# A change to a kernel

A Trainium2 kernel in raw Bass. Each change is traced through the code before it is run; then its result is given, and at the end why.

## The inputs

From the reference program:

~~~python
kernel_name = 'mk_adaln_d2_jaxref_r8_429ca6'
~~~

The reference program's inputs, by name, type and shape:

~~~text
L0_attn_x: float32 [32, 256, 128]
L0_attn_w_q: float32 [128, 128]
L0_attn_w_k: float32 [128, 128]
L0_attn_w_v: float32 [128, 128]
L0_attn_g_q: float32 [8]
L0_attn_g_k: float32 [8]
L0_attn_w_o: float32 [128, 128]
L0_attn_b_o: float32 [128]
L0_attn_gamma: float32 [128]
L0_attn_beta: float32 [128]
L0_ffn_controller: float32 [128, 32, 4]
L0_ffn_f1: float32 [128, 32, 4, 32]
L0_ffn_bias: float32 [32, 4, 32]
L0_ffn_f2: float32 [32, 4, 32, 128]
L0_c: float32 [32, 128]
L0_wmod: float32 [128, 768]
L1_attn_Wq: float32 [128, 128]
L1_attn_bq: float32 [128]
L1_attn_Wk: float32 [128, 128]
L1_attn_bk: float32 [128]
L1_attn_Wv: float32 [128, 128]
L1_attn_bv: float32 [128]
L1_attn_Wo: float32 [128, 128]
L1_attn_bo: float32 [128]
L1_ffn_w1_w: float32 [512, 128]
L1_ffn_w1_s: float32 [512]
L1_ffn_w2_w: float32 [512, 128]
L1_ffn_w2_s: float32 [512]
L1_ffn_h1_w: float32 [512, 512]
L1_ffn_h1_s: float32 [512]
L1_ffn_h2_w: float32 [512, 512]
L1_ffn_h2_s: float32 [512]
L1_ffn_w3_w: float32 [128, 512]
L1_ffn_w3_s: float32 [128]
L1_c: float32 [32, 128]
L1_wmod: float32 [128, 768]
~~~

## The kernel

This version passes the check below. Parts that the changes do not touch are left out, as marked.

~~~python
from contextlib import ExitStack
import numpy as np
import concourse.bass as bass
from concourse import mybir
F32 = mybir.dt.float32
F32R = mybir.dt.float32r
F16 = mybir.dt.float16
BF16 = mybir.dt.bfloat16
I32 = mybir.dt.int32
ALU = mybir.AluOpType
ACT = mybir.ActivationFunctionType
AX = mybir.AxisListType
P = 128
B = 32
T = 256
D = 128
TT = T // P
H = 16
# ... lines 19 to 28 left out
NORM_FLOOR = 1e-24
SPLIT_SCALE = 64.0
COLLAPSE, SHARPNESS = 0.27, 15.0
RSQRT_MAGIC = float(0x5F3759DF)
RSQRT_STEPS = 9
RSQRT_LEAD = 0.375
# ... lines 35 to 40 left out
def wait(eng, sem, n):
    if isinstance(n, int) and n <= 0:
        return
    eng.wait_ge(sem, n)
def keep_busy(nc, dst, ident16, n):
    for _ in range(n):
# ... lines 47 to 56 left out
    def sem(name):
        return dram["semaphores"].enter_context(nc.semaphore("s1_" + name))
    def sb(name, shape, dt=F32):
        return ctx.enter_context(nc.sbuf_tensor("s1_" + name, shape, dt))
    modcol, ident, wqk, bqk, small = (sbuf[k] for k in ("modcol", "ident", "wqk1", "bqk1", "small_scores"))
    squared, most, moved, step = map(sem, ("squared", "most", "moved", "step"))
    mod2, mod2max = sb("mod2", [P, 2, B]), sb("mod2max", [P, 2])
    w2, ones, b2 = sb("w2", [P, 2 * D]), sb("ones", [P, 1]), sb("b2", [1, 2 * D])
    terms, whead, bhead, h2 = sb("terms", [1, 2]), sb("whead", [1, 2 * H]), sb("bhead", [1, 2 * H]), sb("h2", [1, 4])
# ... lines 66 to 100 left out
    def sem(name):
        return dram["semaphores"].enter_context(nc.semaphore(name))
# ... lines 103 to 118 left out
    modcol = sbuf["modcol"]
# ... lines 120 to 140 left out
        def _(act):
            act.wait_ge(cond_loaded, 32)
            nc.scalar.activation(cond_tanh[:, :, :], cond[:, :, :], ACT.Tanh, scale=0.5).then_inc(tanh_ready, 1)
# ... lines 144 to 158 left out
        def _(pool):
            for what, value in dram["fills"]:
                last = nc.gpsimd.memset(what, value)
# ... lines 162 to 205 left out
    def sem(name):
        s = ctx.enter_context(nc.semaphore("a0_" + name))
        numbers.append(s.num)
        return s
    def sb(name, shape, dt=F32):
        return ctx.enter_context(nc.sbuf_tensor("a0_" + name, shape, dt))
    X, ident, ident16 = sbuf["X"], sbuf["ident"], sbuf["ident16"]
    vpad, probs = sbuf["vpad"], sbuf["probs"]
    wqk, wv, wo, gammacol, betacol, gqk = (sbuf[k] for k in ("wqk0", "wv0", "wo0", "gamma", "beta", "gqk"))
    minus_half, eps, biases = sbuf["minus_half"], sbuf["eps"], sbuf["biases"]
# ... lines 216 to 224 left out
    xhat, scaled, h, xn = (sb(n, [P, TT, D]) for n in ("xhat", "scaled", "h", "xn"))
# ... lines 226 to 235 left out
    unread = sb("unread", [P, 1])
# ... lines 237 to 244 left out
    stats1_done, moments1_done, vareps1_done, rstd1_done, xhat_done = map(sem, ("stats1", "moments1", "vareps1", "rstd1", "xhat"))
    scaled_done, h_done = sem("scaled"), sem("h")
    stats2_done, moments2_done, vareps2_done, rstd2_done, xn_done = map(sem, ("stats2", "moments2", "vareps2", "rstd2", "xn"))
    turned, hT_done, xnT_done, qk_psum, vl_psum = map(sem, ("turned", "hT", "xnT", "qk_psum", "vl_psum"))
    squares_done, norm2_done, newton, qkn_done, logits_done = map(sem, ("squares", "norm2", "newton", "qkn", "logits"))
    gate_in_done, gate_tanh_done, gates_done, values_done = map(sem, ("gate_in", "gate_tanh", "gates", "values"))
    hi_done, lo_done, stacks_done, qT_done, kT_done = map(sem, ("hi", "lo", "stacks", "qT", "kT"))
# ... lines 252 to 259 left out
    def tile(b, t):
        return X[:, bass.ds(b * TT + t, 1), :] if not isinstance(b, int) else X[:, b * TT + t:b * TT + t + 1, :]
# ... lines 262 to 304 left out
            def turn(n):
                pe.wait_ge(h_done, n + 1)
                pe.wait_ge(xn_done, n + 1)
                wait(pe, qT_done, n - 1)
                for i, src in enumerate((h, xn)):
                    for t in range(TT):
                        last = nc.tensor.transpose(PT[:, (i * TT + t) * P:(i * TT + t + 1) * P], src[:, t, :], ident[:, :])
                last.then_inc(turned, 1)
# ... lines 313 to 691 left out
        def _(pool):
            pool.sem_clear(range(min(numbers), max(numbers) + 1))
# ... lines 694 to 696 left out
CB_ = 8
NCHUNK = B // CB_
# ... lines 699 to 702 left out
HB = 4
def experts_0(nc, ctx, dram, sbuf, psum):
    def sem(name):
        return dram["semaphores"].enter_context(nc.semaphore("e_" + name))
    def sb(name, shape, dt=F32):
        return ctx.enter_context(nc.sbuf_tensor("e_" + name, shape, dt))
    X, ident, minus_half, eps = (sbuf[k] for k in ("X", "ident", "minus_half", "eps"))
# ... lines 710 to 712 left out
    stats, moments = sb("stats", [P, TT, 6]), sb("moments", [P, TT, 2])
    vareps, rstd = sb("vareps", [P, TT]), sb("rstd", [P, TT])
# ... lines 715 to 721 left out
    relued = [sb(f"relued{i}", [P, EB, CG]) for i in range(ROUNDS)]
# ... lines 723 to 728 stand in the diff
    bank = [psum[:, 512 * i:512 * (i + 1)] for i in range(8)]
    B_HT, B_TAKEN = bank[0][:, 0:T], bank[0][:, T:2 * T]
    B_SCORE, B_OUT = bank[1][:, 0:T], bank[1][:, T:2 * T]
# ... lines 732 to 734 left out
    stats_done, moments_done, vareps_done, rstd_done, centred_done, h_done = map(
        sem, ("stats", "moments", "vareps", "rstd", "centred", "h"))
    turned, turned_done, logits_psum, best_done, takenT_done = map(
        sem, ("turned", "turned_done", "logits_psum", "best", "takenT"))
# ... lines 739 to 762 left out
    with nc.Block() as block:
        @block.sync
        def _(sp):
            def load(n):
                wait(sp, mod_loaded, 16 * n)
                wait(sp, h_done, n - HB + 1)
                sp.dma_start(mod_norm[n % HB][:, :, :], rows_of(n, ROW_CB0, 2)).then_inc(mod_loaded, 16)
            def load_gates(m):
# ... lines 771 to 776 stand in the diff
            for n in range(HB, B):
# ... lines 778 to 783 stand in the diff
        def _(pe):
            def turn(i):
# ... lines 786 to 886 left out
            for i in range(STEPS):
# ... lines 888 to 899 left out
                    second_matrices(i, m, 2 * (s - 2))
# ... lines 901 to 906 stand in the diff
# ... lines 907 to 930 left out
        def _(act):
# ... lines 932 to 948 left out
            def relu(m, r):
# ... lines 950 to 955 stand in the diff
# ... lines 956 to 963 left out
                if s in (2, 3):
                    results_out(act, nc.scalar.copy, given_act, m, 2 * (s - 2) + 1, 2)
                if front(i - 1):
# ... lines 967 to 972 stand in the diff
                wait(pool, moments_done, n + 1)
                nc.gpsimd.tensor_tensor(vareps[:, :], moments[:, :, 1], eps[:, 0:TT], ALU.add).then_inc(vareps_done, 1)
                wait(pool, vareps_done, n + 1)
                wait(pool, h_done, n)
                nc.gpsimd.tensor_tensor(rstd[:, :], vareps[:, :], minus_half[:, 0:TT], ALU.pow).then_inc(rstd_done, 1)
# ... lines 978 to 983 stand in the diff
# ... lines 984 to 987 left out
                if s in QUARTERS:
# ... lines 989 to 994 stand in the diff
                wait(dve, moments_done, n)
                for t in range(TT):
                    last = nc.vector.bn_stats(stats[:, t, :], X[:, n * TT + t, :])
                last.then_inc(stats_done, 1)
# ... lines 999 to 1049 left out
            for i in range(STEPS):
# ... lines 1051 to 1068 left out
                if s in (2, 3):
# ... lines 1070 to 1078 stand in the diff
            sbuf["a1"][key] = dram["semaphores"].enter_context(nc.semaphore("a1_" + name))
        return sbuf["a1"][key]
    def sb(name, shape, dt=F32):
        if name not in sbuf["a1"]:
            sbuf["a1"][name] = ctx.enter_context(nc.sbuf_tensor("a1_" + name, shape, dt))
        return sbuf["a1"][name]
    X, ident, minus_half, eps, modcol = (sbuf[k] for k in ("X", "ident", "minus_half", "eps", "modcol"))
    vpad, wqk, wv, wo, bqk, bv, rope = (sbuf[k] for k in ("vpad1", "wqk1", "wv1", "wo1", "bqk1", "bv1", "rope"))
    mod_gate = [sb(f"mod_gate{i}", [P, 2, D]) for i in range(2)]
    stats, moments, vareps, rstd = sb("stats", [P, TT, 6]), sb("moments", [P, TT, 2]), sb("vareps", [P, TT]), sb("rstd", [P, TT])
    xhat, hT = sb("xhat", [P, TT, D]), [sb(f"hT{i}", [P, T]) for i in range(2)]
# ... lines 1090 to 1097 left out
    delta, unread = sb("delta", [P, TT, D]), sb("unread", [P, 1])
# ... lines 1099 to 1104 left out
    stats_done, moments_done, vareps_done, rstd_done, xhat_done = map(sem, ("stats", "moments", "vareps", "rstd", "xhat"))
    turned, hT_done, qk_psum, qk_done, v_psum, values_done = map(sem, ("turned", "hT", "qk_psum", "qk", "v_psum", "values"))
    by_cos_done, rope_products, rope_done, hi_done, stacks_done = map(sem, ("by_cos", "rope_products", "rope", "hi", "stacks"))
# ... lines 1108 to 1116 left out
    def tile(b, t):
        return X[:, bass.ds(b * TT + t, 1), :] if not isinstance(b, int) else X[:, b * TT + t:b * TT + t + 1, :]
# ... lines 1119 to 1127 left out
    if with_max:
# ... lines 1129 to 1132 left out
        max_psum, rowmax_done, max_hi, max_lo, max_turned, maxT_done, sel_loaded, sel_done = map(
# ... lines 1134 to 1140 stand in the diff
            sp.dma_start(mod_gate[p][:, :, :], gate_rows(n)).then_inc(mod_gate_loaded[p], 16)
# ... lines 1142 to 1150 left out
    def tensor(pe):
        def turn(n):
            pe.wait_ge(xhat_done, n + 1)
            wait(pe, values_done, n - 1)
            for t in range(TT):
                last = nc.tensor.transpose(PT[:, t * P:(t + 1) * P], xhat[:, t, :], ident[:, :])
            last.then_inc(turned, 1)
# ... lines 1158 to 1285 left out
        heads(B - 1, 1, G - 1)
# ... lines 1287 to 1293 stand in the diff
            dst = (kT if k == 1 else qT)[p]
            nc.scalar.copy(dst[:, 2:4, :].rearrange("p g k -> p (g k)"), PQ).then_inc(odd_out, 1)
# ... lines 1296 to 1315 left out
        stacks_out(0, 0, 3)
# ... lines 1317 to 1325 stand in the diff
            pool.wait_ge(moments_done, n + 1)
            nc.gpsimd.tensor_tensor(vareps[:, :], moments[:, :, 1], eps[:, 0:TT], ALU.add).then_inc(vareps_done, 1)
            pool.wait_ge(vareps_done, n + 1)
            wait(pool, xhat_done, n)
            nc.gpsimd.tensor_tensor(rstd[:, :], vareps[:, :], minus_half[:, 0:TT], ALU.pow).then_inc(rstd_done, 1)
# ... lines 1331 to 1348 left out
        norm(1)
        rotate(0)
# ... lines 1351 to 1358 stand in the diff
            for t in range(TT):
                last = nc.vector.bn_stats(stats[:, t, :], tile(n, t)[:, 0, :])
            last.then_inc(stats_done, 1)
            wait(dve, xhat_done, n)
# ... lines 1363 to 1367 left out
        def norm_b(n):
            dve.wait_ge(rstd_done, n + 1)
            wait(dve, turned, n)
            for t in range(TT):
                last = nc.vector.tensor_scalar(xhat[:, t, :], tile(n, t)[:, 0, :], moments[:, t, 0:1], rstd[:, t:t + 1], ALU.subtract, ALU.mult)
            last.then_inc(xhat_done, 1)
# ... lines 1374 to 1504 left out
        split(1)
        stepped(dve, 0, B - 1, 1, 14, step)
# ... lines 1507 to 1514 stand in the diff
            sbuf["a1"][key] = dram["semaphores"].enter_context(nc.semaphore("a1_" + name))
        return sbuf["a1"][key]
    def sb(name, shape, dt=F32):
        if name not in sbuf["a1"]:
            sbuf["a1"][name] = ctx.enter_context(nc.sbuf_tensor("a1_" + name, shape, dt))
        return sbuf["a1"][name]
    X, ident, ident16, minus_half, eps, modcol = (sbuf[k] for k in ("X", "ident", "ident16", "minus_half", "eps", "modcol"))
# ... lines 1522 to 1524 left out
    stats, moments, vareps, rstd = sb("stats", [P, TT, 6]), sb("moments", [P, TT, 2]), sb("vareps", [P, TT]), sb("rstd", [P, TT])
    xhat, hT = sb("xhat", [P, TT, D]), [sb(f"hT{i}", [P, T]) for i in range(2)]
# ... lines 1527 to 1535 left out
    unread = sb("unread", [P, 1])
# ... lines 1537 to 1543 left out
    stats_done, moments_done, vareps_done, rstd_done, xhat_done = map(sem, ("stats", "moments", "vareps", "rstd", "xhat"))
    turned, hT_done, qk_psum, qk_done, v_psum, values_done = map(sem, ("turned", "hT", "qk_psum", "qk", "v_psum", "values"))
    by_cos_done, rope_products, rope_done, hi_done, stacks_done = map(sem, ("by_cos", "rope_products", "rope", "hi", "stacks"))
# ... lines 1547 to 1555 left out
    def tile(b, t):
        return X[:, bass.ds(b * TT + t, 1), :] if not isinstance(b, int) else X[:, b * TT + t:b * TT + t + 1, :]
# ... lines 1558 to 1564 left out
    def there(b):
        return not isinstance(b, int) or 0 <= b < B
    def table(i, lo, hi):
# ... lines 1568 to 1574 stand in the diff
            wait(sp, wo_done, n - 1)
# ... lines 1576 to 1583 left out
    def tensor(pe):
        def turn(n):
            pe.wait_ge(xhat_done, n + 1)
            wait(pe, values_done, n - 1)
            wait(pe, qT_done, n - 1)
            for t in range(TT):
                last = nc.tensor.transpose(PT[:, t * P:(t + 1) * P], xhat[:, t, :], ident[:, :])
            last.then_inc(turned, 1)
# ... lines 1592 to 1660 left out
        def step(b, p):
            for pair in range(CHUNKS // 2):
# ... lines 1663 to 1684 left out
                if pair == 3:
                    if there(b - 1):
# ... lines 1687 to 1694 stand in the diff
            nc.scalar.copy(oT[:, :], PP[:, 0:T]).then_inc(oT_done, 1)
# ... lines 1696 to 1700 left out
        def step(b, p):
            for c in range(CHUNKS):
                if there(b):
                    prob(b, c)
# ... lines 1705 to 1714 stand in the diff
            wait(pool, rstd_done, n)
            pool.wait_ge(moments_done, n + 1)
            nc.gpsimd.tensor_tensor(vareps[:, :], moments[:, :, 1], eps[:, 0:TT], ALU.add).then_inc(vareps_done, 1)
            pool.wait_ge(vareps_done, n + 1)
            wait(pool, xhat_done, n)
            nc.gpsimd.tensor_tensor(rstd[:, :], vareps[:, :], minus_half[:, 0:TT], ALU.pow).then_inc(rstd_done, 1)
# ... lines 1721 to 1726 left out
        def gate(n, p):
# ... lines 1728 to 1730 left out
            pool.wait_ge(xhat_done, n + 1)
            nc.gpsimd.tensor_tensor(tiles(n), tiles(n), mod_gate[p][:, 1:2, :].broadcast_to([P, TT, D]),
                                    ALU.add).then_inc(x_biased, 1)
# ... lines 1734 to 1746 stand in the diff
            wait(dve, moments_done, n)
# ... lines 1748 to 1756 left out
        def norm_b(n):
            dve.wait_ge(rstd_done, n + 1)
            wait(dve, turned, n)
            for t in range(TT):
                last = nc.vector.tensor_scalar(xhat[:, t, :], tile(n, t)[:, 0, :], moments[:, t, 0:1], rstd[:, t:t + 1], ALU.subtract, ALU.mult)
            last.then_inc(xhat_done, 1)
# ... lines 1763 to 1800 left out
        def low(n, p):
            dve.wait_ge(hi_done, n + 1)
            nc.vector.tensor_tensor(kstack[p][:, :, 2:4, :], twice(1), kstack[p][:, :, 0:2, :], ALU.subtract)
            nc.vector.tensor_tensor(qstack[p][:, :, 1:4:2, :], twice(0), qstack[p][:, :, 0:4:2, :], ALU.subtract).then_inc(stacks_done, 1)
# ... lines 1805 to 1829 left out
        def step(b, p):
            if there(b + 2):
                turned_out(b + 2, p)
            if there(b - 2):
# ... lines 1834 to 1839 stand in the diff
                add_biases(b + 2)
            if there(b + 1):
                values(b + 1, 1 - p)
            if there(b + 2):
# ... lines 1844 to 1849 stand in the diff
                divide(b - 1)
# ... lines 1851 to 1853 left out
            if there(b + 1):
# ... lines 1855 to 1860 stand in the diff
    vpad = sbuf["vpad1"]
    zeroed = dram["semaphores"].enter_context(nc.semaphore("s1_zeroed"))
    with nc.Block() as block:
        @block.gpsimd
        def _(pool):
# ... lines 1866 to 1874 left out
        def _(dve):
            nc.vector.tensor_copy(sbuf["ident_r"][:, :], sbuf["ident"][:, :])
FT = 512
FTT = FT // P
FB = FT // T
NT = B * T // FT
# ... lines 1881 to 1889 stand in the diff
            sbuf["ffn"][key] = dram["semaphores"].enter_context(nc.semaphore("f_" + name))
        return sbuf["ffn"][key]
    def sb(name, shape, dt=F32):
# ... lines 1893 to 1911 stand in the diff
    tanh_done, gated_done = sem("tanh"), sem("gated")
    psum_done = [sem(f"psum{i}") for i in range(4)]
# ... lines 1914 to 1921 stand in the diff
        return ap[:, bass.ds(n * FB + i, 1)] if not isinstance(n, int) else ap[:, n * FB + i:n * FB + i + 1]
# ... lines 1923 to 1951 left out
    def tensor(pe):
# ... lines 1953 to 1958 left out
        def product(dst, layer, w0, k, first, last):
            parts = (hi, lo) if split else (full,)
            for i, part in enumerate(parts):
                ins = nc.tensor.matmul(dst, weights[:, w0:w0 + P], part[layer][:, k, :],
# ... lines 1963 to 1974 stand in the diff
            wait(pe, full_done[1], n * KH + (m - 1))
            first, second = pair(m)
# ... lines 1977 to 2003 left out
        def step(n):
# ... lines 2005 to 2007 left out
            for m in range(KH):
# ... lines 2009 to 2012 left out
                if m == 1 and norms:
                    turn(n + 2)
            for m in range(KH):
# ... lines 2016 to 2025 stand in the diff
    def scalar(act):
        def high(n, k):
            act.wait_ge(full_done[1], n * KH + (k + 1))
# ... lines 2029 to 2058 left out
        for m in range(KH):
            gate(0, m)
            if split:
# ... lines 2062 to 2081 stand in the diff
                low(1, n + 1, 0)
                low(1, n + 1, 1)
            if norms:
                low(0, n + 2, 0)
            if gated_next:
                low(1, n + 1, 2)
# ... lines 2088 to 2131 stand in the diff
            nc.vector.scalar_tensor_tensor(out=gated[:, m % 2, :], in0=tanh[:, m % 2, :], scalar=1.0, in1=pair(m)[0],
                                           op0=ALU.add, op1=ALU.mult).then_inc(gated_done, 1)
            dve.wait_ge(gated_done, n * KH + (m + 1))
# ... lines 2135 to 2144 left out
        def residual(n):
            dve.wait_ge(turned_back, n + 1)
            nc.vector.tensor_tensor(tiles(n), tiles(n), bank[6].rearrange("p (t d) -> p t d", t=FTT), ALU.add).then_inc(x_done, 1)
# ... lines 2148 to 2163 stand in the diff
                gate(n + 1, 2)
                gate(n + 1, 3)
            low(3, n, 1)
# ... lines 2167 to 2228 stand in the diff
            return ctx.enter_context(nc.sbuf_tensor(name, shape, dt))
        psum_all = ctx.enter_context(nc.psum_tensor("psum_all", [P, 8 * 512], F32))
        psum = psum_all[:, :]
        X = sb("X", [P, B * TT, D])
        sbuf = {
# ... lines 2234 to 2248 stand in the diff
        dram["out"], dram["out_stored"] = out_view, ctx.enter_context(nc.semaphore("out_stored"))
        dram["loads"] = [(sbuf["ident"][:, :], ins["ident"])]
        dram["fills"] = [(sbuf["minus_half"][:, :], -0.5), (sbuf["eps"][:, :], LN_EPS)]
        dram["fills"] += [(sbuf["biases"][:, i:i + 1], v) for i, v in enumerate((-COLLAPSE * SHARPNESS, 0.625, 0.3125))]
        dram["experts_loaded"], dram["ffn_loaded"] = ctx.enter_context(nc.semaphore("experts_loaded")), ctx.enter_context(nc.semaphore("ffn_loaded"))
# ... lines 2254 to 2266 left out
        with ExitStack() as layer:
            def sbe(name, shape, dt=F32):
                return layer.enter_context(nc.sbuf_tensor(name, shape, dt))
# ... lines 2270 to 2294 left out
            with ExitStack() as first:
                experts_0(nc, first, dram, sbuf, psum)
        with ExitStack() as layer:
# ... lines 2298 to 2322 stand in the diff
                    @block.sync
                    def _(sp):
                        either(sp, small, "sync", bounded, general)
                    @block.tensor
                    def _(pe):
                        either(pe, small, "tensor", bounded, general)
                    @block.scalar
                    def _(act):
                        either(act, small, "scalar", bounded, general)
                    @block.gpsimd
                    def _(pool):
                        either(pool, small, "gpsimd", bounded, general)
# ... lines 2335 to 2345 stand in the diff
                    def _(sp):
                        either(sp, fits, "sync", exact, general)
                    @block.tensor
                    def _(pe):
                        either(pe, fits, "tensor", exact, general)
                    @block.scalar
                    def _(act):
                        either(act, fits, "scalar", exact, general)
                    @block.gpsimd
                    def _(pool):
                        either(pool, fits, "gpsimd", exact, general)
                    @block.vector
                    def _(dve):
                        either(dve, fits, "vector", exact, general)
# ... lines 2360 to 2408 left out
    ins = {k: nc.dram_tensor(f"in_{k}", v.shape, mybir.dt.from_np(v.dtype), kind="ExternalInput").ap() for k, v in arrays.items()}
# ... lines 2410 to 2412 left out
~~~

## The check

Each version is built for the chip and then run in the instruction-level simulator with its race detector on. The run must end, and the outputs must be finite and agree with the reference within bounds. A version can fail by a data race, a semaphore race, a deadlock, NaN or inf, wrong values, a read of memory that it has not written, or a refusal by the build. The simulator fills memory that was never written with NaN and refuses most reads of bytes that still belong to an earlier tile. The race detector takes semaphore waits and drains, with what follows from them, as order. Queue order serves between TensorE's matmuls and transposes, except in the row-tile case below; on another engine it does not order a compute instruction's write after an earlier compute instruction's read, whatever the distance. It also counts as data races, when nothing orders them, two engines on one PSUM bank and 32-partition quadrant, reads included; two matmuls from different row tiles of one tiling mode into one bank and quadrant; and two Pool instructions in which different Q7 cores both read or both write the same 16 partitions, the cores being counted from each operand's start partition. A wait on an engine's compute instruction covers its earlier compute instructions. Most reads of SBUF or PSUM bytes last written under another tensor's name are refused, padding included.

## Change 1, to the kernel above

~~~diff
--- before.py
+++ after.py
@@ -723,6 +723,13 @@
     givenT = [sb(f"givenT{i}", [P, TG, D]) for i in range(4)]
     delta = [sb(f"delta{i}", [P, TT, D]) for i in range(2)]
     unread = sb("unread", [P, 1])
+    pieces = dram["check_pieces"]
+    piece = [sb(f"piece{i}", [P, CHECK]) for i in range(2)]
+    piece_r, lost_sums = sb("piece_r", [P, CHECK], F32R), sb("lost_sums", [P, len(pieces)])
+    worst, total = sb("worst", [P, 1]), sb("total", [1, 1])
+    piece_loaded, piece_rounded, piece_compared, piece_summed = map(
+        sem, ("piece_loaded", "piece_rounded", "piece_compared", "piece_summed"))
+    worst_done, worst_turned, total_done = map(sem, ("worst", "worst_turned", "total"))
     tie_parts, part_rows = sb("tie_parts", [P, GT], BF16), sb("part_rows", [P, P], BF16)
     sent = [s[:, :].rearrange("p (s g) -> p s g", g=CG) for s in slots]
     given = [s[:, :].rearrange("p (g s) -> p g s", s=SLOTS) for s in slots]
@@ -771,6 +778,10 @@
                 wait(sp, delta_done, m * CB_)
                 for j in range(CB_):
                     sp.dma_start(gates[:, j, :], rows_of(m * CB_ + j, ROW_GB0, 1)).then_inc(gates_loaded, 16)
+            def load_piece(k):
+                if 0 <= k < len(pieces):
+                    wait(sp, piece_summed, k - 1)
+                    sp.dma_start(piece[k % 2][:, :], pieces[k]).then_inc(piece_loaded, 16)
             for n in range(HB):
                 load(n)
             load_gates(0)
@@ -778,6 +789,7 @@
                 if n % CB_ == 0 and n >= 3 * CB_:
                     load_gates(n // CB_ - 2)
                 load(n)
+                load_piece(n - HB - 1)
             for m in range(NCHUNK - 2, NCHUNK):
                 load_gates(m)
         @block.tensor
@@ -901,6 +913,9 @@
                 if s in QUARTERS:
                     turn_back(m, 4 * (s - 4))
                     turn_back(m, 4 * (s - 4) + 1)
+                if m == NCHUNK - 1 and s == 5:
+                    wait(pe, worst_done, 1)
+                    nc.tensor.matmul(bank[7][0:1, 0:P], worst[:, :], ident[:, :], start=True, stop=True).then_inc(worst_turned, 1)
                 if i in HALVED:
                     send_half(i, 0)
                 if front(i):
@@ -950,6 +965,14 @@
                 wait(act, inner_done, m * ROUNDS + (r + 1))
                 wait(act, given_psum, (m - 1) * ROUNDS + (r + 1))
                 nc.scalar.activation(relued[r][:, :, :], inner[r % 2][:, :, :], ACT.Relu).then_inc(relued_done, 1)
+            def round_piece(k):
+                wait(act, piece_loaded, 16 * (k + 1))
+                wait(act, piece_compared, k)
+                nc.scalar.copy(piece_r[:, :], piece[k % 2][:, :]).then_inc(piece_rounded, 1)
+            def sum_piece(k):
+                wait(act, piece_compared, k + 1)
+                nc.scalar.activation(piece[k % 2][:, :], piece[k % 2][:, :], ACT.Abs,
+                                     accum_out=lost_sums[:, k:k + 1]).then_inc(piece_summed, 1)
             for i in range(STEPS):
                 m, s = back(i)
                 if i <= B:
@@ -967,6 +990,10 @@
                     sent_out(i - 1)
                 if s in QUARTERS:
                     turned_out(act, nc.scalar.copy, givenT_act, m, 4 * (s - 4) + 3)
+                if 0 <= i - 2 < len(pieces):
+                    sum_piece(i - 2)
+                if 0 <= i - 1 < len(pieces):
+                    round_piece(i - 1)
         @block.gpsimd
         def _(pool):
             def root(n):
@@ -978,6 +1005,10 @@
             def residual(n):
                 wait(pool, delta_done, n + 1)
                 nc.gpsimd.tensor_tensor(tiles(n), tiles(n), delta[n % 2][:, :, :], ALU.add).then_inc(x_done, 1)
+            def compare_piece(k):
+                wait(pool, piece_rounded, k + 1)
+                nc.gpsimd.tensor_tensor(piece[k % 2][:, :], piece[k % 2][:, :], piece_r[:, :].bitcast(F32),
+                                        ALU.subtract).then_inc(piece_compared, 1)
             for n in range(3):
                 root(n)
             for i in range(STEPS):
@@ -989,6 +1020,8 @@
                     residual(m * CB_ + 2 * (s - 4))
                 if front(i + 3):
                     root(i + 3)
+                if 0 <= i - 1 < len(pieces):
+                    compare_piece(i - 1)
         @block.vector
         def _(dve):
             def centre(n):
@@ -1070,9 +1103,18 @@
                     results_out(dve, nc.vector.tensor_copy, given_dve, m, 2 * (s - 2) + 1, 0)
                 if front(i + 3):
                     centre(i + 3)
+                if i == len(pieces) + 2:
+                    wait(dve, piece_summed, len(pieces))
+                    nc.vector.tensor_reduce(worst[:, :], lost_sums[:, :], AX.X, ALU.max).then_inc(worst_done, 1)
+                if m == NCHUNK - 1 and s == 6:
+                    wait(dve, worst_turned, 1)
+                    nc.vector.tensor_reduce(total[:, :], bank[7][0:1, 0:P], AX.X, ALU.max).then_inc(total_done, 1)
+                if m == NCHUNK - 1 and s == 7:
+                    wait(dve, total_done, 1)
+                    nc.vector.tensor_scalar(sbuf["exact_weights"][:, :], total[:, :], EXACT_BELOW, None, ALU.is_le)
 SMALL_SCORE = 40.0
 STACK_ORDER = (1, 0, 3, 2)
-def attention_1(nc, ctx, dram, sbuf, psum, with_max):
+def attention_1(nc, ctx, dram, sbuf, psum, with_max, ffn_opening):
     def sem(name):
         key = "sem_" + name
         if key not in sbuf["a1"]:
@@ -1134,7 +1176,6 @@
             sem, ("max_psum", "rowmax", "max_hi", "max_lo", "max_turned", "maxT", "sel_loaded", "sel"))
     def table(i, lo, hi):
         return rope[:, i, :, lo:hi].unsqueeze(2).broadcast_to([P, TT, 2 * H, hi - lo])
-    round_piece, compare_piece, sum_piece = weight_check(nc, dram, sbuf)
     def sync(sp):
         def load_gate(n, p):
             wait(sp, x_done, n - 1)
@@ -1287,7 +1328,13 @@
         turn_sums(B - 1)
         turn_heads(B - 1)
         project_out(B - 1)
+        ffn_opening["tensor"](pe)
     def scalar(act):
+        def round_weights(act, i):
+            if i == 0:
+                act.wait_ge(dram["ffn_loaded"], 16 * len(dram["ffn_loads"]))
+            part = slice(i * WEIGHTS // PIECES, (i + 1) * WEIGHTS // PIECES)
+            nc.scalar.copy(sbuf["weights_r"][:, part], sbuf["weights"][:, part])
         def stacks_out(n, p, k):
             act.wait_ge(stacks_psum, n * 4 + (STACK_ORDER.index(k) + 1))
             wait(act, scores_ready, n * CHUNKS - CHUNKS)
@@ -1317,9 +1364,7 @@
         stepped(act, 0, B - 1, 1, 14, step)
         oT_out(B - 1)
         for i in range(PIECES):
-            round_piece(act, i)
-        for i in range(PIECES):
-            sum_piece(act, i)
+            round_weights(act, i)
     def gpsimd(pool):
         def norm(n):
             wait(pool, rstd_done, n)
@@ -1351,8 +1396,7 @@
         norm(2)
         rotate(1)
         stepped(pool, 0, B - 1, 1, 14, step)
-        for i in range(PIECES):
-            compare_piece(pool, i)
+        ffn_opening["gpsimd"](pool)
     def vector(dve):
         def norm_a(n):
             wait(dve, moments_done, n)
@@ -1507,8 +1551,9 @@
         sums_out(B - 1)
         divide(B - 1)
         residual(B - 1, 1)
+        ffn_opening["vector"](dve)
     return {"sync": sync, "tensor": tensor, "scalar": scalar, "gpsimd": gpsimd, "vector": vector}
-def attention_1_bounded(nc, ctx, dram, sbuf, psum):
+def attention_1_bounded(nc, ctx, dram, sbuf, psum, ffn_opening):
     def sem(name):
         key = "sem_" + name
         if key not in sbuf["a1"]:
@@ -1568,7 +1613,6 @@
         return rope[:, i, :, lo:hi].unsqueeze(2).broadcast_to([P, TT, 2 * H, hi - lo])
     def every(eng, step):
         stepped(eng, -3, B + 1, 4, 12, step)
-    round_piece, compare_piece, sum_piece = weight_check(nc, dram, sbuf)
     def sync(sp):
         def load_gate(n, p):
             wait(sp, x_biased, n - 1)
@@ -1687,8 +1731,15 @@
                         project_out(b - 1, 1 - p)
                     if there(b + 3):
                         turn(b + 3)
+                    elif b in (B - 1, B):
+                        ffn_opening["turn"](pe, b - (B - 1))
         every(pe, step)
     def scalar(act):
+        def round_weights(act, i):
+            if i == 0:
+                act.wait_ge(dram["ffn_loaded"], 16 * len(dram["ffn_loads"]))
+            part = slice(i * WEIGHTS // PIECES, (i + 1) * WEIGHTS // PIECES)
+            nc.scalar.copy(sbuf["weights_r"][:, part], sbuf["weights"][:, part])
         def oT_out(n):
             act.wait_ge(heads_turned, n + 1)
             wait(act, projected, n)
@@ -1705,10 +1756,7 @@
                 if c == 5 and there(b - 1):
                     oT_out(b - 1)
             if isinstance(b, int) and 0 <= b < PIECES:
-                round_piece(act, b)
-            if isinstance(b, int) and b >= B:
-                for i in range(2 * (b - B), 2 * (b - B) + 2):
-                    sum_piece(act, i)
+                round_weights(act, b)
         every(act, step)
     def gpsimd(pool):
         def norm(n):
@@ -1734,13 +1782,15 @@
         def step(b, p):
             if there(b + 3):
                 norm(b + 3)
+            elif b == B - 1:
+                ffn_opening["norm"](pool, 0)
+            elif b == B:
+                ffn_opening["low"](pool, 0)
+                ffn_opening["norm"](pool, 1)
             if there(b + 2):
                 rotate(b + 2)
             if there(b):
                 gate(b, p)
-            if isinstance(b, int) and B - 3 <= b <= B:
-                for i in {B - 3: (0,), B - 2: (1,), B: (2, 3)}.get(b, ()):
-                    compare_piece(pool, i)
         every(pool, step)
     def vector(dve):
         def norm_a(n):
@@ -1834,6 +1884,8 @@
                 residual(b - 2)
             if there(b + 3):
                 norm_a(b + 3)
+            elif b in (B - 1, B):
+                ffn_opening["norm_a"](dve, b - (B - 1))
             if there(b - 1):
                 sums_out(b - 1)
             if there(b + 2):
@@ -1844,6 +1896,8 @@
                 cosines(b + 2)
             if there(b + 3):
                 norm_b(b + 3)
+            elif b in (B - 1, B):
+                ffn_opening["norm_b"](dve, b - (B - 1))
             if there(b + 1):
                 keys_out(b + 1, 1 - p)
             if there(b - 1):
@@ -1855,6 +1909,9 @@
                 queries_out(b + 1, 1 - p)
             if there(b + 2):
                 low(b + 2, p)
+            elif b == B - 1:
+                ffn_opening["scales_out"](dve)
+                ffn_opening["modulate"](dve, 0, True)
         every(dve, step)
     return {"sync": sync, "tensor": tensor, "scalar": scalar, "gpsimd": gpsimd, "vector": vector}
 def attention_1_setup(nc, ctx, dram, sbuf, psum):
@@ -1881,9 +1938,97 @@
 HID = 512
 KH = HID // P
 EXACT_BELOW = 0.0
+CHECK = 256
 PIECES = 4
 W1, W2, H1, H2, W3, WEIGHTS = 0, HID, 2 * HID, 2 * HID + KH * HID, 2 * HID + 2 * KH * HID, 2 * HID + 2 * KH * HID + KH * D
-def ffn_1(nc, ctx, dram, sbuf, psum, split):
+def ffn_1_opening(nc, ctx, dram, sbuf, psum):
+    def sem(name):
+        sbuf["ffn"]["sem_" + name] = dram["semaphores"].enter_context(nc.semaphore("f_" + name))
+        return sbuf["ffn"]["sem_" + name]
+    def sb(name, shape, dt=F32):
+        sbuf["ffn"][name] = ctx.enter_context(nc.sbuf_tensor("ffn_" + name, shape, dt))
+        return sbuf["ffn"][name]
+    X, ident, minus_half, eps, modcol = (sbuf[k] for k in ("X", "ident", "minus_half", "eps", "modcol"))
+    scales, raw, out_scale = (sbuf[k] for k in ("scales", "raw_scales", "out_scale"))
+    stats, moments, vareps, rstd = sb("stats", [P, FTT, 6]), sb("moments", [P, FTT, 2]), sb("vareps", [P, FTT]), sb("rstd", [P, FTT])
+    xhat, unread = sb("xhat", [P, FTT, D]), sb("unread", [P, 1])
+    full, hi, lo = sb("full0", [P, 1, FT]), sb("hi0", [P, 1, FT], F32R), sb("lo0", [P, 1, FT], F32R)
+    stats_done, moments_done, vareps_done, rstd_done, xhat_done, turned = map(
+        sem, ("stats", "moments", "vareps", "rstd", "xhat", "turned"))
+    full_done, hi_done, lo_done, psum_done = map(sem, ("full0", "hi0", "lo0", "psum0"))
+    turned_psum = psum[:, 6 * 512:7 * 512]
+    def tile(n, t):
+        return X[:, bass.ds(n * FTT + t, 1), :][:, 0, :] if not isinstance(n, int) else X[:, n * FTT + t, :]
+    def col(ap, n, i):
+        return ap[:, bass.ds(n * FB + i, 1)] if not isinstance(n, int) else ap[:, n * FB + i:n * FB + i + 1]
+    def scales_out(dve):
+        dve.wait_ge(dram["ffn_loaded"], 16 * len(dram["ffn_loads"]))
+        nc.vector.tensor_scalar(scales[:, 0, :], raw[:, 0, :], 0.5, None, ALU.mult)
+        nc.vector.scalar_tensor_tensor(out=scales[:, 1, :], in0=raw[:, 0, :], scalar=0.5, in1=raw[:, 1, :], op0=ALU.mult, op1=ALU.mult)
+        nc.vector.tensor_copy(scales[:, 2:4, :], raw[:, 2:4, :])
+        nc.vector.tensor_scalar(out_scale[:, :], modcol[:, 4, :], raw[:, 4, 0:1], None, ALU.mult)
+    def norm_a(dve, n):
+        wait(dve, moments_done, n)
+        for t in range(FTT):
+            last = nc.vector.bn_stats(stats[:, t, :], tile(n, t))
+        last.then_inc(stats_done, 1)
+        wait(dve, xhat_done, n)
+        dve.wait_ge(stats_done, n + 1)
+        nc.vector.memset(unread[:, :], 0.0)
+        for t in range(FTT):
+            last = nc.vector.bn_aggr(moments[:, t, :], stats[:, t, :])
+        last.then_inc(moments_done, 1)
+    def norm(pool, n):
+        wait(pool, rstd_done, n)
+        pool.wait_ge(moments_done, n + 1)
+        nc.gpsimd.tensor_tensor(vareps[:, :], moments[:, :, 1], eps[:, 0:FTT], ALU.add).then_inc(vareps_done, 1)
+        pool.wait_ge(vareps_done, n + 1)
+        wait(pool, xhat_done, n)
+        nc.gpsimd.tensor_tensor(rstd[:, :], vareps[:, :], minus_half[:, 0:FTT], ALU.pow).then_inc(rstd_done, 1)
+    def norm_b(dve, n):
+        dve.wait_ge(rstd_done, n + 1)
+        wait(dve, turned, n)
+        for t in range(FTT):
+            last = nc.vector.tensor_scalar(xhat[:, t, :], tile(n, t), moments[:, t, 0:1], rstd[:, t:t + 1], ALU.subtract, ALU.mult)
+        last.then_inc(xhat_done, 1)
+    def turn(pe, n):
+        pe.wait_ge(xhat_done, n + 1)
+        wait(pe, full_done, n)
+        for t in range(FTT):
+            last = nc.tensor.transpose(turned_psum[:, t * P:(t + 1) * P], xhat[:, t, :], ident[:, :])
+        last.then_inc(turned, 1)
+    def modulate(dve, n, split):
+        dve.wait_ge(turned, n + 1)
+        wait(dve, psum_done, n * KH)
+        for i in range(FB):
+            last = nc.vector.tensor_scalar(full[:, 0, i * T:(i + 1) * T], turned_psum[:, i * T:(i + 1) * T],
+                                           col(modcol[:, 2, :], n, i), col(modcol[:, 3, :], n, i), ALU.mult, ALU.add)
+        last.then_inc(full_done, 1)
+        if split:
+            dve.wait_ge(full_done, n + 1)
+            nc.vector.tensor_copy(hi[:, 0, :], full[:, 0, :]).then_inc(hi_done, 1)
+    def low(pool, n):
+        pool.wait_ge(hi_done, n + 1)
+        pool.wait_ge(full_done, n + 1)
+        wait(pool, psum_done, n * KH)
+        nc.gpsimd.tensor_tensor(lo[:, 0, :], full[:, 0, :], hi[:, 0, :].bitcast(F32), ALU.subtract).then_inc(lo_done, 1)
+    def tensor(pe):
+        turn(pe, 0)
+        turn(pe, 1)
+    def gpsimd(pool):
+        norm(pool, 0)
+        low(pool, 0)
+        norm(pool, 1)
+    def vector(dve):
+        scales_out(dve)
+        norm_a(dve, 0)
+        norm_b(dve, 0)
+        modulate(dve, 0, True)
+        norm_a(dve, 1)
+        norm_b(dve, 1)
+    return {"scales_out": scales_out, "norm_a": norm_a, "norm": norm, "norm_b": norm_b, "turn": turn, "modulate": modulate,
+            "low": low, "tensor": tensor, "gpsimd": gpsimd, "vector": vector}
+def ffn_1(nc, ctx, dram, sbuf, psum, split, opening):
     def sem(name):
         key = "sem_" + name
         if key not in sbuf["ffn"]:
@@ -1893,19 +2038,15 @@
         if name not in sbuf["ffn"]:
             sbuf["ffn"][name] = ctx.enter_context(nc.sbuf_tensor("ffn_" + name, shape, dt))
         return sbuf["ffn"][name]
-    X, ident, minus_half, eps, modcol = (sbuf[k] for k in ("X", "ident", "minus_half", "eps", "modcol"))
+    X, ident = sbuf["X"], sbuf["ident"]
     scales, out_scale = sbuf["scales"], sbuf["out_scale"]
     weights = sbuf["weights_r"] if split else sbuf["weights"]
-    stats, moments, vareps, rstd = sb("stats", [P, FTT, 6]), sb("moments", [P, FTT, 2]), sb("vareps", [P, FTT]), sb("rstd", [P, FTT])
-    xhat, unread = sb("xhat", [P, FTT, D]), sb("unread", [P, 1])
     tanh, gated = sb("tanh", [P, 2, FT]), sb("gated", [P, 2, FT])
     y = sb("y", [P, FT])
     full = [sb(f"full{i}", [P, KH if i else 1, FT]) for i in range(4)]
     hi = [sb(f"hi{i}", [P, KH if i else 1, FT], F32R) for i in range(4)]
     lo = [sb(f"lo{i}", [P, KH if i else 1, FT], F32R) for i in range(4)]
     bank = [psum[:, 512 * i:512 * (i + 1)] for i in range(8)]
-    stats_done, moments_done, vareps_done, rstd_done, xhat_done, turned = map(
-        sem, ("stats", "moments", "vareps", "rstd", "xhat", "turned"))
     full_done = [sem(f"full{i}") for i in range(4)]
     hi_done, lo_done = [sem(f"hi{i}") for i in range(4)], [sem(f"lo{i}") for i in range(4)]
     lo_dve = [sem(f"lo_dve{i}") for i in range(4)]
@@ -1914,8 +2055,6 @@
     y_done, turned_back, x_done = sem("y"), sem("turned_back"), sem("x_done")
     blocks = [1, KH, KH, KH]
     sums = [KH, KH, KH, 1]
-    def tile(n, t):
-        return X[:, bass.ds(n * FTT + t, 1), :][:, 0, :] if not isinstance(n, int) else X[:, n * FTT + t, :]
     def tiles(n):
         return X[:, bass.ds(n * FTT, FTT), :] if not isinstance(n, int) else X[:, n * FTT:(n + 1) * FTT, :]
     def col(ap, n, i):
@@ -1963,12 +2102,8 @@
                                        start=first and i == 0, stop=last and i == len(parts) - 1)
             return ins
         def turn(n):
-            pe.wait_ge(xhat_done, n + 1)
-            wait(pe, full_done[0], n)
             wait(pe, x_done, n - 3)
-            for t in range(FTT):
-                last = nc.tensor.transpose(bank[6][:, t * P:(t + 1) * P], xhat[:, t, :], ident[:, :])
-            last.then_inc(turned, 1)
+            opening["turn"](pe, n)
         def gates(n, m):
             if m == 0:
                 value_ready(0, n, 0)
@@ -2016,10 +2151,8 @@
                 hidden(2, n, H2, m)
                 if m == 1 and not first:
                     turn_back(n - 1)
-        turn(0)
         for m in range(KH):
             gates(0, m)
-        turn(1)
         stepped_tiles(pe, step)
         last_layer(NT - 1)
         turn_back(NT - 1)
@@ -2062,20 +2195,13 @@
                 high(0, m)
         stepped_tiles(act, step)
     def gpsimd(pool):
-        def norm(n):
-            wait(pool, rstd_done, n)
-            pool.wait_ge(moments_done, n + 1)
-            nc.gpsimd.tensor_tensor(vareps[:, :], moments[:, :, 1], eps[:, 0:FTT], ALU.add).then_inc(vareps_done, 1)
-            pool.wait_ge(vareps_done, n + 1)
-            wait(pool, xhat_done, n)
-            nc.gpsimd.tensor_tensor(rstd[:, :], vareps[:, :], minus_half[:, 0:FTT], ALU.pow).then_inc(rstd_done, 1)
         def low(layer, n, k):
             if split:
                 make_low(pool, nc.gpsimd.tensor_tensor, layer, n, k)
         def step(n):
             gated_next, norms = not is_last(n, 1), not is_last(n, 2)
             if norms:
-                norm(n + 2)
+                opening["norm"](pool, n + 2)
             low(2, n, 0)
             low(2, n, 2)
             if gated_next:
@@ -2088,44 +2214,14 @@
                 low(1, n + 1, 3)
             low(3, n, 0)
             low(3, n, 2)
-        norm(0)
-        low(0, 0, 0)
-        norm(1)
         for k in range(KH):
             low(1, 0, k)
         low(0, 1, 0)
         stepped_tiles(pool, step)
     def vector(dve):
-        def norm_a(n):
-            wait(dve, moments_done, n)
-            for t in range(FTT):
-                last = nc.vector.bn_stats(stats[:, t, :], tile(n, t))
-            last.then_inc(stats_done, 1)
-            wait(dve, xhat_done, n)
-            dve.wait_ge(stats_done, n + 1)
-            nc.vector.memset(unread[:, :], 0.0)
-            for t in range(FTT):
-                last = nc.vector.bn_aggr(moments[:, t, :], stats[:, t, :])
-            last.then_inc(moments_done, 1)
-        def norm_b(n):
-            dve.wait_ge(rstd_done, n + 1)
-            wait(dve, turned, n)
-            for t in range(FTT):
-                last = nc.vector.tensor_scalar(xhat[:, t, :], tile(n, t), moments[:, t, 0:1], rstd[:, t:t + 1], ALU.subtract, ALU.mult)
-            last.then_inc(xhat_done, 1)
         def low(layer, n, k):
             if split:
                 make_low(dve, nc.vector.tensor_tensor, layer, n, k)
-        def modulate(n):
-            dve.wait_ge(turned, n + 1)
-            wait(dve, psum_done[0], n * KH)
-            for i in range(FB):
-                last = nc.vector.tensor_scalar(full[0][:, 0, i * T:(i + 1) * T], bank[6][:, i * T:(i + 1) * T],
-                                               col(modcol[:, 2, :], n, i), col(modcol[:, 3, :], n, i), ALU.mult, ALU.add)
-            last.then_inc(full_done[0], 1)
-            if split:
-                dve.wait_ge(full_done[0], n + 1)
-                nc.vector.tensor_copy(hi[0][:, 0, :], full[0][:, 0, :]).then_inc(hi_done[0], 1)
         def gate(n, m):
             dve.wait_ge(tanh_done, n * KH + (m + 1))
             wait(dve, full_done[1], n * KH + (m - 1))
@@ -2148,16 +2244,16 @@
         def step(n):
             first, gated_next, norms = isinstance(n, int) and n == 0, not is_last(n, 1), not is_last(n, 2)
             if norms:
-                norm_a(n + 2)
+                opening["norm_a"](dve, n + 2)
             low(2, n, 1)
             if norms:
-                norm_b(n + 2)
+                opening["norm_b"](dve, n + 2)
             low(2, n, 3)
             if gated_next:
                 gate(n + 1, 0)
                 gate(n + 1, 1)
             if norms:
-                modulate(n + 2)
+                opening["modulate"](dve, n + 2, split)
             if not first:
                 y_out(n - 1)
             if gated_next:
@@ -2167,62 +2263,13 @@
             if not first:
                 residual(n - 1)
             low(3, n, 3)
-        norm_a(0)
-        norm_b(0)
-        modulate(0)
-        norm_a(1)
-        norm_b(1)
         for m in range(KH):
             gate(0, m)
-        modulate(1)
+        opening["modulate"](dve, 1, split)
         stepped_tiles(dve, step)
         y_out(NT - 1)
         residual(NT - 1)
     return {"sync": sync, "tensor": tensor, "scalar": scalar, "gpsimd": gpsimd, "vector": vector}
-def weight_check(nc, dram, sbuf):
-    weights, weights_r, lost, lost_sums = (sbuf[k] for k in ("weights", "weights_r", "lost", "lost_sums"))
-    rounded, compared, summed = (dram[k] for k in ("rounded", "compared", "summed"))
-    def piece(i):
-        return slice(i * WEIGHTS // PIECES, (i + 1) * WEIGHTS // PIECES)
-    def round_piece(act, i):
-        if i == 0:
-            act.wait_ge(dram["ffn_loaded"], 16 * len(dram["ffn_loads"]))
-        nc.scalar.copy(weights_r[:, piece(i)], weights[:, piece(i)]).then_inc(rounded, 1)
-    def compare_piece(pool, i):
-        pool.wait_ge(rounded, i + 1)
-        wait(pool, summed, i - 1)
-        nc.gpsimd.tensor_tensor(lost[:, i % 2, :], weights[:, piece(i)], weights_r[:, piece(i)].bitcast(F32),
-                                ALU.subtract).then_inc(compared, 1)
-    def sum_piece(act, i):
-        act.wait_ge(compared, i + 1)
-        nc.scalar.activation(lost[:, i % 2, :], lost[:, i % 2, :], ACT.Abs, accum_out=lost_sums[:, i:i + 1]).then_inc(summed, 1)
-    return round_piece, compare_piece, sum_piece
-def ffn_1_setup(nc, ctx, dram, sbuf, psum):
-    def sem(name):
-        return dram["semaphores"].enter_context(nc.semaphore("s2_" + name))
-    def sb(name, shape, dt=F32):
-        return ctx.enter_context(nc.sbuf_tensor("s2_" + name, shape, dt))
-    ident, scales, raw, lost_sums = (sbuf[k] for k in ("ident", "scales", "raw_scales", "lost_sums"))
-    moved, reduced, worst_done = map(sem, ("moved", "reduced", "worst"))
-    worst, total = sb("worst", [P, 1]), sb("total", [1, 1])
-    with nc.Block() as block:
-        @block.tensor
-        def _(pe):
-            pe.wait_ge(worst_done, 1)
-            nc.tensor.matmul(psum[0:1, 0:P], worst[:, :], ident[:, :], start=True, stop=True).then_inc(moved, 1)
-        @block.vector
-        def _(dve):
-            dve.wait_ge(dram["summed"], PIECES)
-            nc.vector.tensor_reduce(worst[:, :], lost_sums[:, :], AX.X, ALU.max).then_inc(worst_done, 1)
-            dve.wait_ge(dram["ffn_loaded"], 16 * len(dram["ffn_loads"]))
-            nc.vector.tensor_scalar(scales[:, 0, :], raw[:, 0, :], 0.5, None, ALU.mult)
-            nc.vector.scalar_tensor_tensor(out=scales[:, 1, :], in0=raw[:, 0, :], scalar=0.5, in1=raw[:, 1, :], op0=ALU.mult, op1=ALU.mult)
-            nc.vector.tensor_copy(scales[:, 2:4, :], raw[:, 2:4, :])
-            nc.vector.tensor_scalar(sbuf["out_scale"][:, :], sbuf["modcol"][:, 4, :], raw[:, 4, 0:1], None, ALU.mult)
-            dve.wait_ge(moved, 1)
-            nc.vector.tensor_reduce(total[:, :], psum[0:1, 0:P], AX.X, ALU.max).then_inc(reduced, 1)
-            dve.wait_ge(reduced, 1)
-            nc.vector.tensor_scalar(sbuf["exact_weights"][:, :], total[:, :], EXACT_BELOW, None, ALU.is_le)
 def adaln_program(nc, ins, out):
     with ExitStack() as ctx:
         def sb(name, shape, dt=F32):
@@ -2234,15 +2281,17 @@
             "X": X, "ident": sb("ident", [P, P]), "ident16": sb("ident16", [P, P], F16),
             "modcol": sb("modcol", [P, 5, B]), "minus_half": sb("minus_half", [P, 8]),
             "eps": sb("eps", [P, 8]), "biases": sb("biases", [P, 3]),
-            "small_scores": sb("small_scores", [1, 1], I32),
+            "small_scores": sb("small_scores", [1, 1], I32), "exact_weights": sb("exact_weights", [1, 1], I32),
         }
+        check_pieces = [ins[k][:, lo:lo + CHECK] for k, n in (("w1", HID), ("w2", HID), ("h1", KH * HID), ("h2", KH * HID), ("w3", KH * D))
+                        for lo in range(0, n, CHECK)]
         x_view = ins["x"].rearrange("b (t p) d -> p (b t) d", p=P)
         out_view = out.rearrange("b (t p) d -> p (b t) d", p=P)
         table = nc.dram_tensor("modulation_table", [B, ROWS, D], F32, kind="Internal").ap()
         dram = {
             "x": x_view, "table": table,
             "condT": [ins["c0T"], ins["c1T"]], "wmod": [ins["wmod0"], ins["wmod1"]],
-            "bo": [ins["bo0"], ins["bo1"]],
+            "bo": [ins["bo0"], ins["bo1"]], "check_pieces": check_pieces,
         }
         dram["semaphores"] = ctx
         dram["first_x_loaded"] = [ctx.enter_context(nc.semaphore(f"first_x_loaded{n}")) for n in range(FIRST)]
@@ -2298,25 +2347,23 @@
             def sb2(name, shape, dt=F32):
                 return layer.enter_context(nc.sbuf_tensor(name, shape, dt))
             sbuf["weights"], sbuf["weights_r"] = sb2("weights", [P, WEIGHTS]), sb2("weights_r", [P, WEIGHTS], F32R)
-            sbuf["raw_scales"], sbuf["lost_sums"] = sb2("raw_scales", [P, 5, KH]), sb2("lost_sums", [P, PIECES])
-            for name in ("rounded", "compared", "summed"):
-                dram[name] = ctx.enter_context(nc.semaphore("weights_" + name))
+            sbuf["raw_scales"] = sb2("raw_scales", [P, 5, KH])
             sbuf["scales"], sbuf["out_scale"] = sb2("scales", [P, 4, KH]), sb2("out_scale", [P, B])
-            sbuf["exact_weights"], sbuf["ffn"] = sb2("exact_weights", [1, 1], I32), {}
+            sbuf["ffn"] = {}
             dram["ffn_loads"] = [(sbuf["weights"][:, lo:hi], ins[k]) for k, lo, hi in (
                 ("w1", W1, W2), ("w2", W2, H1), ("h1", H1, H2), ("h2", H2, W3), ("w3", W3, WEIGHTS))]
             dram["ffn_loads"] += [(sbuf["raw_scales"][:, :, :].rearrange("p i k -> p (i k)"), ins["scales"])]
+            ffn_opening = ffn_1_opening(nc, layer, dram, sbuf, psum)
             with ExitStack() as part:
                 def sb1(name, shape, dt=F32):
                     return part.enter_context(nc.sbuf_tensor(name, shape, dt))
                 sbuf["vpad1"] = [sb1(f"vpad1_{i}", [P, TT, H, 32]) for i in range(2)]
                 sbuf["sel"], sbuf["sel_loaded"] = sb1("sel", [P, H, P], F32R), sb1("sel_loaded", [P, H, P])
                 sbuf["ident_r"] = sb1("ident_r", [P, P], F32R)
-                sbuf["lost"] = sb1("lost", [P, 2, WEIGHTS // PIECES])
                 small = sbuf["small_scores"]
                 sbuf["a1"], dram["sel"] = {}, ins["sel"]
-                general = attention_1(nc, part, dram, sbuf, psum, True)
-                bounded = attention_1_bounded(nc, part, dram, sbuf, psum)
+                general = attention_1(nc, part, dram, sbuf, psum, True, ffn_opening)
+                bounded = attention_1_bounded(nc, part, dram, sbuf, psum, ffn_opening)
                 with ExitStack() as first:
                     attention_1_setup(nc, first, dram, sbuf, psum)
                 with nc.Block() as block:
@@ -2335,11 +2382,9 @@
                     @block.vector
                     def _(dve):
                         either(dve, small, "vector", bounded, general)
-            with ExitStack() as first:
-                ffn_1_setup(nc, first, dram, sbuf, psum)
             with ExitStack() as part:
-                general = ffn_1(nc, part, dram, sbuf, psum, False)
-                exact = ffn_1(nc, part, dram, sbuf, psum, True)
+                general = ffn_1(nc, part, dram, sbuf, psum, False, ffn_opening)
+                exact = ffn_1(nc, part, dram, sbuf, psum, True, ffn_opening)
                 fits = sbuf["exact_weights"]
                 with nc.Block() as block:
                     @block.sync
~~~

### Trace

1. The diff in order.
 - `experts_0`: new `piece0/1`, `piece_r`, `lost_sums`, `worst`, `total` and seven semaphores.
 - SP: `load_piece(n - HB - 1)` after each `load(n)`.
 - PE: `worst` against `ident` into `bank[7][0:1, 0:P]` at the last chunk's s == 5.
 - ACT: `sum_piece(i - 2)`, then `round_piece(i - 1)`, at the end of a step.
 - Pool: `compare_piece(i - 1)` after `root(i + 3)`.
 - DVE: reductions at i == 24 and at s == 6 and 7 of the last chunk.
 - Both attentions: `weight_check` goes, `round_weights` comes without an increment, and the opening of the ffn is called at the tail.
 - `ffn_1_opening`: owns `stats`, `moments`, `xhat`, `full0`, `hi0`, `lo0`, their semaphores and PSUM bank 6.
 - `ffn_1`: loses its own norm, turn and modulate, and calls the shared ones.
 - `ffn_1_setup` removed; `exact_weights` moves to the outer allocation.

2. Piece count. w1 gives 512/256 = 2, w2 gives 2, h1 gives 2048/256 = 8, h2 gives 8, w3 gives 512/256 = 2: 22 pieces. `WEIGHTS` is 1024 + 2048 + 2048 + 512 = 5632 = 22 × 256, so all weights are covered. SP runs n = 4..31, so k = -1..26, and the guard keeps 0..21. All 22 are loaded.

3. Is a piece buffer overwritten early? `load_piece(k)` does `wait(sp, piece_summed, k - 1)`. For k = 2 it needs 1, so piece 0 has been summed before slot 0 is refilled. For k = 21 it needs 20, so piece 19 is summed before slot 1 is refilled. Data reuse is closed.

4. Compute chain for k = 0. ACT copies `piece[0]` to `piece_r` and sets `piece_rounded` to 1. Pool subtracts in place after that and sets `piece_compared` to 1. ACT sums after `piece_compared` 1. For k = 1 ACT waits for `piece_compared` 1 before rewriting `piece_r`, which orders it behind Pool's read. `lost_sums` gets one column per k, 22 in all, and DVE waits for `piece_summed` 22 at i = 24; ACT reaches sum 21 at i = 23. Each access here has its wait.

5. Which increments can meet the wait on `piece_loaded`? ACT has `wait(act, piece_loaded, 16 * (k + 1))`, and every piece's DMA increments that one semaphore. For k = 0 the wait is 16. Piece 0 is issued at n = 5 and piece 1 at n = 6. Before piece 1, `wait(sp, piece_summed, 0)` returns at once, because `wait` drops n <= 0. Nothing in `load_piece` waits on `piece_loaded`.

6. Could the neighbour `load(6)` order it? It waits for `mod_loaded` 96 and for `h_done` 6 - 4 + 1 = 3. `mod_loaded` counts only the modulation loads. `h_done` 3 means the normalised batch 2. That batch needs `root(2)`, which Pool issues in its prologue `for n in range(3)`, before every `compare_piece`. ACT's `round_piece(0)` sits at the end of step 1. Pool's `root(3)`, at step 0, waits for `h_done` 3 as well, ahead of `compare_piece(0)` at step 1. So `h_done` 3 precedes that compare on Pool and cannot come from it; no printed line makes it depend on piece 0 having landed.

7. A middle trip. Piece 10 is issued at n = 15 and piece 11 at n = 16. Piece 11 waits for `piece_summed` 10, which covers pieces 0 to 9 only. `load(16)` waits for `h_done` 13, which is batch 12. Pool's `root(13)` at step 10 also needs it, before `compare_piece(10)` at step 11. Piece 10 may therefore be in flight when piece 11 is issued. The wait for 176 can be filled partly by piece 11's increments. At the last pair, piece 21 waits for `piece_summed` 20, and piece 20 is again uncovered.

8. Does the common SP queue order the increments? The Trainium skill's page on DMA bandwidth and descriptors states that a DMA's 16 increments come from engines that finish independently, that completion is not FIFO per issuing engine, and that two DMAs in flight sharing one semaphore can meet the wait early. The kernel itself avoids this: `load(n)` waits `mod_loaded` 16 * n before the next issue, and `mod_gate_loaded[p]` has one semaphore per slot. `load_piece` has neither, so the wait is ambiguous. The suspicion stands.

9. Could SP deadlock? `load_piece(19)` stands behind `load_gates(1)` at n = 24, which waits for `delta_done` 8; ACT needs piece 19 at step 20. `back` and `STEPS` are left out, so the lag cannot be computed; no cycle is shown.

10. PSUM bank 7. The PE matmul has `worst` and `ident` fp32 in SBUF and its output on partition 0; DVE waits for `worst_turned`, then for `total_done`. The other users of bank 7 are in left-out lines, so no collision is shown.

11. Opening in the bounded branch. At b = 31 DVE runs `norm_a(0)`, which reads batches 0 and 1, then `norm_b(0)`, `scales_out` and `modulate(0)`. Pool runs `norm(0)` at 31 and `low(0)`, `norm(1)` at 32; PE turns 0 at 31 and 1 at 32. `low(0)` needs `hi_done` 1 from `modulate(0)`, which needs `turned` 1 from PE at 31: no cycle. `norm_b(1)` waits for `turned` 1 before `xhat` is rewritten. PE's second turn waits for `full_done` 1, which frees bank 6 from DVE's read. Use of bank 6 by the attention tail is unseen.

12. Later reads in `ffn_1`. `weights_r` and `scales` are written in the attention block and read in the next block. The shared semaphores continue: `modulate(1)` waits for `turned` 2, and `full_done`, made by the opening under `sem_full0`, is found again by key. `exact_weights` is written in `experts_0` under its outer name and read later. These agree.

13. The forecast rests on `piece_loaded`: the detector should meet it at the first `round_piece` waits, before the attention or the ffn run. The chain on `piece` data orders everything after landing, but the landing is counted by a semaphore that two DMAs may raise together. The remaining doubt is whether unseen waits serialise them. A semaphore race is expected.

Verdict before the run: it fails with a semaphore race (chance of passing: 20 in 100).

### Result

The version failed with a semaphore race.

~~~text
SemaphoreRace: SP (I-3473) increments semaphore 168:e_piece_loaded from 16 to 32 and is not ordered after Activation (I-6228)'s wait for it >= 16, which can be met by SP (I-3469) (incremented it to 16) and also by this update: on hardware the wait may pass after either.
~~~

## Trying a fix

Steps 5 and 8 found this. SP's I-3469 and I-3473 are the loads of pieces 0 and 1, and Activation's I-6228 is `round_piece(0)`'s wait for 16 on `e_piece_loaded`. Each increment after the first must follow the previous load's landing; waiting in `load_piece` needs no further semaphore.

~~~diff
--- before.py
+++ after.py
@@ -781,4 +781,5 @@
             def load_piece(k):
                 if 0 <= k < len(pieces):
+                    wait(sp, piece_loaded, 16 * k)
                     wait(sp, piece_summed, k - 1)
                     sp.dma_start(piece[k % 2][:, :], pieces[k]).then_inc(piece_loaded, 16)
~~~

Before issuing piece k, SP now waits for 16 * k, so every later increment is ordered after the increments that Activation's wait counts. The earlier DMA is already issued and its landing needs nothing further from SP, so the line adds no cycle and no allocation. The `piece_summed` wait still protects the slots. The remaining risk is a fault this race hid, above all the unseen uses of PSUM banks 6 and 7. Chance of passing: 74 in 100.

The patched version passed the check.

The pass confirms that ordering each load behind the landing of the one before closes the fault; the patched version was not run on a chip. An increment ordered after Activation's wait would be safe too, but that wait itself follows the landing, so with one semaphore for both slots the patch adds the least order that serves. It gives up the overlap of two piece transfers, which one semaphore per slot could keep, while a load can still overlap the compute on the previous piece.

## Why change 1 failed

For a wait for at least a count, an increment that it did not count is safe when ordered after the wait or after the increments counted; the second piece load's increment had neither order. Before the change no pieces were streamed: `round_piece` waited once for the full `16 * len(dram["ffn_loads"])`.

The Trainium skill's DMA page gives the chip side: two DMAs in flight on one semaphore can fill the count early. ACT could then read an incomplete piece and spoil the sum behind `exact_weights`.

The trace in hindsight. The forecast was right, and the deciding steps 5, 6 and 8 hold. One slip had no effect on it: step 1 lists DVE reductions at s == 6 and 7, but the operation at s == 7 is the `tensor_scalar` comparison with `EXACT_BELOW`. Step 13's doubt about unseen waits is settled for pieces 0 and 1. Step 9 (`back`, `STEPS`), step 10 (other users of bank 7) and the end of step 11 (bank 6 in the attention tail) rested on left-out lines. The failing run does not settle them. The patched version keeps those parts and passed the check, with one more SP wait in the stream of step 9.

To carry over. When a change adds a double-buffered DMA stream, check whether piece k + 1 can be issued before both the landing of piece k and the consumer's wait for it. If it can, a single counting semaphore for both slots leaves that wait ambiguous, even where the buffer reuse itself is guarded.
